# A change to a kernel

A Trainium2 kernel in raw Bass. Each change is traced through the code before it is run; then its result is given, and at the end why.

## The inputs

From the reference program:

~~~python
kernel_name = 'mk_gnn_resnorm_d2_gnn_r8_e5a633'
~~~

The reference program's inputs, by name, type and shape:

~~~text
x: float32 [6250, 256]
src: int32 [100000]
dst: int32 [100000]
L0_gnn_weight: float32 [512, 256]
L0_gnn_bias: float32 [256]
L1_gnn_W_gc: float32 [256, 256]
L1_gnn_b_gc: float32 [256]
L1_gnn_W_res: float32 [256, 256]
L1_gnn_b_res: float32 [256]
L1_gnn_Wg: float32 [256, 64]
L1_gnn_bg: float32 [64]
L1_gnn_w1: float32 [64, 256, 512]
L1_gnn_b1: float32 [64, 512]
L1_gnn_w2: float32 [64, 512, 256]
L1_gnn_b2: float32 [64, 256]
L1_gnn_gamma: float32 [256]
L1_gnn_beta: float32 [256]
~~~

## The kernel

This version passes the check below. Parts that the changes do not touch are left out, as marked.

~~~python
from contextlib import ExitStack
import concourse.bass as bass
from concourse import mybir
F32 = mybir.dt.float32
BF16 = mybir.dt.bfloat16
I32 = mybir.dt.int32
I16 = mybir.dt.int16
U8 = mybir.dt.uint8
F16 = mybir.dt.float16
U32 = mybir.dt.uint32
ALU = mybir.AluOpType
ACT = mybir.ActivationFunctionType
AX = mybir.AxisListType.X
P = 128
QUAD = 4
ROW = QUAD * P
WIN = 128
GROUP = 8
WINS = GROUP // QUAD
# ... lines 20 to 28 left out
SEVEN = 7
# ... lines 30 to 34 left out
def ds(start, size):
    return slice(start, start + size) if isinstance(start, int) else bass.ds(start, size)
def wait_count(eng, sem, count):
    if not isinstance(count, int) or count > 0:
        eng.wait_ge(sem, count)
def dense_plan():
    first, tile = [], 0
# ... lines 42 to 44 left out
    groups, used = [], [0, 0, 0]
# ... lines 46 to 61 left out
def in_pairs(eng, tiles, body):
    body(0, [0, 1])
    with eng.Fori(1, tiles // 2) as j:
        body(j, [2 * j, 2 * j + 1])
    if tiles % 2:
        body(tiles // 2, [tiles - 1])
def in_sevens(eng, tiles, body):
    n = tiles // SEVEN
    body(0, list(range(SEVEN)))
    with eng.Fori(1, n - 1) as j:
        body(j, [SEVEN * j + b for b in range(SEVEN)])
    body(n - 1, [SEVEN * (n - 1) + b for b in range(SEVEN)])
def gnn_kernel(nc, x, src, dst, w0, bias0, w_gc, b_gc, w_res, b_res, w_gate, b_gate,
               w1, b1, w2, b2, gamma, beta, out):
    N, D = x.shape
    EDGES = src.shape[0]
    NE, _, H = w1.shape
    DC = D // P
    HC = H // P
    NT = -(-N // P)
    LAST = N - (NT - 1) * P
    NWIN = -(-EDGES // (2 * GROUP * P)) * 2 * WINS
    ET = QUAD * NWIN
    IT = ET // (2 * GROUP)
    assert IT == NT and NT % 2 == 1 and NT % SEVEN == 0 and D == 2 * P and NE <= P
    TD, groups = dense_plan()
# ... lines 88 to 120 left out
        for st in range(ST + 1):
# ... lines 122 to 132 left out
    NG7 = NT // SEVEN
    CH = -(-NWIN // P)
    LASTROWS = NWIN - (CH - 1) * P
# ... lines 136 to 142 stand in the diff
    h_d = nc.dram_tensor("h_scratch", (NT * P, D), F32).ap()
# ... lines 144 to 150 stand in the diff
        def sem(name):
            return ctx.enter_context(nc.semaphore(name))
        acc = sb("acc", [P, DC, ACCW], F32)
        X = sb("X", [P, NT, D], F32)
        Y = sb("Y", [P, NT, D], F32)
# ... lines 156 to 163 left out
        gath = sb("gath", [P, 2, GROUP, D], F32)
# ... lines 165 to 173 left out
        iota_lo = sb("iota_lo", [P, P], BF16)
        iota_hi = sb("iota_hi", [P, NT], BF16)
# ... lines 176 to 190 stand in the diff
        HISTB = [banks[2][:, NT * k:NT * (k + 1)] for k in range(2)]
# ... lines 192 to 204 left out
        rows = yflat[0:1, 4 * cols + 8 * ET:]
# ... lines 206 to 210 left out
        gflat = gath[:, :, :, :].rearrange("p a k d -> p (a k d)")
        aflat = acc[:, :, :].rearrange("p c n -> p (c n)")
        at = [0]
        def carve(flat, n, pattern=None, dt=F32, **dims):
            a = flat[:, at[0]:at[0] + n]
            at[0] += n
            if dt is not F32:
                a = a.bitcast(dt)
            return a.rearrange(pattern, **dims) if pattern else a
# ... lines 220 to 229 left out
        at[0] = 4 * D + 2 * D
        G = SEVEN
        logit = carve(gflat, G * NE, "p (t e) -> p t e", t=G)
        top8 = carve(gflat, 8 * G, "p (t e) -> p t e", t=G)
# ... lines 234 to 236 left out
        before = carve(gflat, NE // 2, dt=BF16)
        both_sum = carve(gflat, NE)
        rank = carve(gflat, 2 * G)
# ... lines 240 to 246 stand in the diff
            .rearrange("p (t k e) -> p t k e", t=G, k=2)
        iota_e = carve(gflat, NE)
# ... lines 249 to 256 left out
        at[0] = 0
        w1_s = carve(aflat, 2 * DC * H, "p (b c h) -> p b c h", b=2, c=DC)
        w2_s = carve(aflat, 2 * HC * D, "p (b c d) -> p b c d", b=2, c=HC)
        b2_s = carve(aflat, 2 * D, "p (b d) -> p b d", b=2)
        xg_s = carve(aflat, 2 * D, "p (b d) -> p b d", b=2)
        xgT = carve(aflat, 2 * D, "p (b c n) -> p b c n", b=2, c=DC)
        hT = carve(aflat, 2 * H, "p (b c n) -> p b c n", b=2, c=HC)
# ... lines 264 to 281 stand in the diff
        at[0] = GROUP * D
        iota_far = carve(gflat, FARW)
# ... lines 284 to 290 left out
        const_set = sem("const_set")
# ... lines 292 to 307 left out
        dense_done = sem("dense_done")
# ... lines 309 to 315 stand in the diff
        hist_ready = sem("hist_ready")
# ... lines 317 to 319 left out
        x_in = [sem(f"x_in{k}") for k in range(SEVEN)]
        x_turned = sem("x_turned")
        xT_ready = sem("xT_ready")
# ... lines 323 to 331 stand in the diff
        sums_final = sem("sums_final")
# ... lines 333 to 336 left out
        far_mm = [sem(f"far_mm{k}") for k in range(2)]
# ... lines 338 to 344 stand in the diff
        sums_used = sem("sums_used")
# ... lines 346 to 351 left out
        rsqrt_asked = sem("rsqrt_asked")
        x2_ready = sem("x2_ready")
        x2_kept = sem("x2_kept")
        x2_stored = sem("x2_stored")
# ... lines 356 to 360 left out
        slots_ready = sem("slots_ready")
        route_step = sem("route_step")
# ... lines 363 to 367 left out
        bid_full = [sem(f"bid_full{b}") for b in range(2)]
        w1_full = [sem(f"w1_full{b}") for b in range(2)]
        w2_full = [sem(f"w2_full{b}") for b in range(2)]
        gid_step = sem("gid_step")
# ... lines 372 to 377 left out
        gelu_done = sem("gelu_done")
# ... lines 379 to 390 stand in the diff
        last_in = sem("last_in")
# ... lines 392 to 399 left out
        def spaced_wait(eng, s, count):
            if isinstance(count, int):
                wait_count(eng, s, count)
            else:
                eng.wait_ge(s, count)
                eng.sem_inc(spacer, 1)
        def parts(tiles):
            if isinstance(tiles[-1], int) and tiles[-1] == NT - 1:
                return [(0, 2, P, 0), (2, 2, P, 1), (4, 2, P, 2), (6, 1, LAST, 3)]
            return [(0, 2, P, 0), (2, 2, P, 1), (4, 3, P, 2)]
        def tile_rows(d, first, n, rows):
            return d[ds(first, n * rows), :].rearrange("(t p) d -> p t d", p=rows)
        def bcast(vec, n=P):
            return vec.rearrange("(a n) -> a n", a=1).to_broadcast([n, vec.shape[0]])
        def load_w2(eng, e, b, cond=None):
            eng.dma_start(w2_s[:, b, :, :], w2[ds(e, 1), :, :].rearrange(
                "a (c p) d -> p (a c) d", p=P), cond=cond).then_inc(w2_full[b], 16)
            eng.dma_start(b2_s[:, b, :], b2[ds(e, 1), :].to_broadcast([P, D]), cond=cond
                         ).then_inc(w2_full[b], 16)
# ... lines 419 to 423 left out
        def _(sp):
# ... lines 425 to 430 left out
            for vec, t, loaded in ((src, srcI, src_in), (dst, dstI, dst_in)):
                tv = t.rearrange("p (c e) -> p c e", c=CH)
                sp.dma_start(tv[0:n_full, CH - 1, :], vec[(CH - 1) * P * ROW:FULL * ROW]
                             .rearrange("(p e) -> p e", e=ROW)).then_inc(loaded, 16)
# ... lines 435 to 441 stand in the diff
            w0v = w0.rearrange("(c p) n -> p c n", p=P)
            load_x(0, SEVEN)
            sp.dma_start(w0_s[:, 0:DC, :], w0v[:, 0:DC, :]).then_inc(weights_in, 16)
            sp.dma_start(bias_s[:, :], bcast(bias0)).then_inc(weights_in, 16)
            sp.dma_start(wg_s[:, :, :], w_gate.rearrange("(c p) n -> p c n", p=P)).then_inc(weights_in, 16)
            sp.dma_start(bg_s[:, :], bcast(b_gate)).then_inc(weights_in, 16)
# ... lines 448 to 450 left out
            sp.dma_start(X[0:LAST, NT - 1, :], x[P * (NT - 1):N, :]).then_inc(x_in[SEVEN - 1], 16)
# ... lines 452 to 465 left out
            sp.dma_start(bias2_s[:, :], bcast(b_res)).then_inc(bias1_in, 16)
            sp.wait_ge(x_biased, NT)
            sp.dma_start(bias_s[:, :], bcast(b_gc)).then_inc(bias1_in, 16)
            sp.wait_ge(sums_mm, NT)
            sp.dma_start(w0_s[:, 0:DC, :], w_res.rearrange("(c p) n -> p c n", p=P)).then_inc(weights1_in, 16)
            def store_h(_, tiles):
                for first, n, _, k in parts(tiles):
                    sp.wait_ge(h_ready, tiles[first] + n)
# ... lines 474 to 479 left out
            load_back(1)
# ... lines 481 to 496 stand in the diff
                sp.dma_start(b1r_s[0:HC, b, :], b1[ds(e, 1), :].rearrange(
# ... lines 498 to 500 left out
            for b in range(2):
# ... lines 502 to 512 stand in the diff
            load_w1(e, 0, fresh)
# ... lines 514 to 520 stand in the diff
                    load_w1(e, 1 - b, fresh)
            for b in range(2):
                spaced_wait(sp, yo_stored[b], 16 * pairs)
# ... lines 524 to 537 stand in the diff
                    sp.dma_start(tile_rows(out, P * tiles[first], n, rows), X[0:rows, ds(tiles[first], n), :]
                                 ).then_inc(out_stored[k], 16)
            in_sevens(sp, NT, store_out)
            for k in range(4):
                sp.wait_ge(out_stored[k], 16 * (NG7 if k < 3 else 1))
        @block.gpsimd
        def _(pool):
            pool.memset(X[:, NT - 1, :], 1.0).then_inc(pads_set, 1)
# ... lines 546 to 548 left out
            pool.memset(ident[:, :], 0.0).then_inc(const_set, 1)
            pool.memset(ones_f[:, :], 1.0).then_inc(const_set, 1)
            pool.iota(iota_w[:, :], pattern=[[1, WIN]], base=0, channel_multiplier=0,
                      allow_small_or_imprecise_dtypes=True).then_inc(const_set, 1)
            pool.iota(iota_lo[:, :], pattern=[[1, P]], base=0, channel_multiplier=0,
                      allow_small_or_imprecise_dtypes=True).then_inc(const_set, 1)
            pool.iota(iota_code[:, :], pattern=[[1, CODES]], base=0, channel_multiplier=0,
                      allow_small_or_imprecise_dtypes=True).then_inc(const_set, 1)
            pool.iota(iota_hi[:, :], pattern=[[1, NT]], base=0, channel_multiplier=0,
                      allow_small_or_imprecise_dtypes=True).then_inc(const_set, 1)
            pool.wait_ge(const_set, 1)
# ... lines 560 to 568 stand in the diff
                    half, k = t // GROUP % 2, t % GROUP
# ... lines 570 to 573 left out
                    pool.indirect_dma_start(
                        out=gath[:, half, k, :], out_offset=None, in_=table,
                        in_offset=bass.IndirectOffsetOnAxis(ap=idx_t[:, TD + t:TD + t + 1], axis=0),
                    ).then_inc(gath_full[half * GROUP + k], 16)
            def far_gathers(L, table):
                pool.wait_ge(acc_step, acc_final[L])
                beyond = pool.value_load(flag_s[0:1, 0:1], min_val=0, max_val=ET * P)
                with pool.If(beyond > 0):
                    pool.iota(iota_far, pattern=[[1, FARW]], base=0, channel_multiplier=0,
                              allow_small_or_imprecise_dtypes=True).then_inc(far_const, 1)
# ... lines 584 to 610 left out
            pool.iota(iota_b, pattern=[[1, BL]], base=0, channel_multiplier=0,
                      allow_small_or_imprecise_dtypes=True).then_inc(route_const, 1)
# ... lines 613 to 618 left out
            pool.affine_select(out=upper, in_=upper, compare_op=ALU.is_gt, fill=0.0, base=0,
                               pattern=[[1, P]], channel_multiplier=-1).then_inc(route_const, 1)
            pool.affine_select(out=upto, in_=upto, compare_op=ALU.is_ge, fill=0.0, base=0,
                               pattern=[[1, NE]], channel_multiplier=-1).then_inc(route_const, 1)
            def store_slots(_, groups):
                for b, g in enumerate(groups):
                    spaced_wait(pool, slots_ready, g + 1)
                    for t in range(G):
# ... lines 627 to 642 stand in the diff
# ... lines 643 to 646 left out
            def blocks(j):
                for b in range(2):
                    blk = 2 * j + b
# ... lines 650 to 665 stand in the diff
            def scale_y(_, tiles):
# ... lines 667 to 671 left out
        def _(act):
# ... lines 673 to 686 left out
            def keep_panels(st):
                n = first_panel[st]
                code = QUAD * first_unit[st]
                for w, _, unit_parts in units_at[st]:
                    for slot, _, tiles, _, last in unit_parts:
                        code += tiles
                        if last:
# ... lines 694 to 699 left out
# ... lines 700 to 710 stand in the diff
                    if st + 1 < NT:
                        if (st + 1) % SEVEN == 0:
                            act.wait_ge(x_in[(st + 1) // SEVEN], 32 if st + 1 == NT - SEVEN else 16)
# ... lines 714 to 719 left out
            act.activation(rdeg[:, RS_OUT, :], rdeg[:, TMP, :], ACT.Sqrt).then_inc(sqrt_done, 1)
            act.wait_ge(sums_final, 1)
            def stage_first(i):
                spaced_wait(act, sums_mm, i - 1)
# ... lines 724 to 755 left out
            def stage_sums(tiles):
                for b, i in enumerate(tiles):
                    spaced_wait(act, sums_mm, NT + i - 1)
                    act.activation(sums_s[:, b, :, :], acc[:, :, ds(P * i, P)], ACT.Copy
                                   ).then_inc(sums_staged[b], 1)
            def keep_x2(tiles):
                for b, i in enumerate(tiles):
                    act.wait_ge(x2_turned, i + 1)
                    act.activation(x2T[:, b, :, :], banks[2 + b][:, 0:D].rearrange("p (c n) -> p c n", c=DC),
                                   ACT.Copy).then_inc(x2T_ready, 1)
                for b, i in enumerate(tiles):
                    spaced_wait(act, x2_ready, i + 1)
                    act.activation(Y[:, ds(i, 1), :].rearrange("p a d -> p (a d)"), x2_s[:, b, :], ACT.Copy
# ... lines 769 to 785 stand in the diff
# ... lines 786 to 792 left out
            def hidden(j):
                for b in range(2):
# ... lines 795 to 797 left out
                    spaced_wait(act, yo_ready, blk + 1)
# ... lines 799 to 802 left out
            def square_y(_, tiles):
                for b, i in enumerate(tiles):
                    spaced_wait(act, var_mm, i + 1 - SEVEN)
                    spaced_wait(act, centred, i + 1)
# ... lines 807 to 815 stand in the diff
            pe.wait_ge(const_set, 7)
            for n, (t, made) in enumerate(((srcF, 1), (srcF, 1), (dstF, 2), (dstF, 2))):
# ... lines 818 to 904 left out
            def step(L, st):
                e = hist_first[st] if L == 0 else HU + first_unit[st]
                if L == 0:
                    pe.wait_ge(hist_ready, e + 1)
                    degrees(e)
                    e += 1
                n = TD * L + QUAD * first_unit[st]
                p = NPAN * L + first_panel[st]
                lo, hi = slices_at[st][1:]
                chunks = 1 + sum(len(unit[2]) for unit in units_at[st])
                k = 1
                dense(L, st, lo, lo + (hi - lo) // chunks)
                for _, _, unit_parts in units_at[st]:
                    pe.wait_ge(hist_ready, e + 1)
                    for part in unit_parts:
                        build(L, n, p, e, part)
                        p += part[4]
                        dense(L, st, lo + (hi - lo) * k // chunks, lo + (hi - lo) * (k + 1) // chunks)
                        k += 1
                    if L == 0:
                        degrees(e)
                    n += QUAD
                    e += 1
                if st < NT:
                    turn_x(L, st)
                if L == 0:
                    pe.wait_ge(hist_ready, e + 1)
                    degrees(e)
                sums(L, st)
                if st < NT:
                    prep(L, st)
# ... lines 936 to 950 left out
                def body(pair, tiles):
                    for b, i in enumerate(tiles):
                        pe.wait_ge(sums_staged[b], L * ((NT + 1 - b) // 2) + pair + 1)
                        wait_count(pe, x2_ready if L else sums_used, i - 1)
                        for c in range(DC):
                            last = pe.matmul(banks[b][:, 0:D], sums_s[:, b, c, :], w[:, c0 + c, :],
                                             start=(c == 0), stop=(c == DC - 1))
                        last.then_inc(sums_mm, 1)
# ... lines 959 to 1040 left out
            def product2(blk, n_before, b):
                wait_count(pe, yo_ready, blk - 1)
                pe.wait_ge(w2_full[b], 32 * (n_before + 1))
# ... lines 1044 to 1057 left out
                    product2(blk, j, b)
# ... lines 1059 to 1076 stand in the diff
            def link(ins):
                steps[0] += 1
                ins.then_inc(dve_step, 1)
                dve.wait_ge(dve_step, steps[0])
# ... lines 1081 to 1085 left out
            dve.sem_inc(tabs_made, 1)
            dve.wait_ge(dst_in, 3 * 16)
            link(v.tensor_copy(dstF, dstI))
            dve.sem_inc(tabs_made, 1)
            link(v.tensor_reduce(wmin, dstF.rearrange("p (c e) -> p c e", c=2 * CH), AX, ALU.min))
            link(v.tensor_scalar(wmin, wmin, float(N - 1), None, ALU.min))
            dve.sem_inc(tabs_made, 1)
# ... lines 1093 to 1137 left out
            dve.sem_inc(tabs_made, 1)
# ... lines 1139 to 1144 left out
            link(v.tensor_copy(lohi_t[:, 2, :], dstN.bitcast(I32)))
            dve.wait_ge(flag_summed, 1)
# ... lines 1147 to 1153 stand in the diff
                    dve.wait_ge(pairs_done, GROUP // 2 * (g - 1))
                v.tensor_tensor(onehot[:, st % 2, :, :],
                                iota_w[:, :].unsqueeze(1).to_broadcast([P, GROUP, WIN]),
                                rel_t[:, GROUP * st:GROUP * (st + 1)].unsqueeze(2)
                                .to_broadcast([P, GROUP, WIN]), ALU.is_equal).then_inc(onehot_ready, 1)
# ... lines 1159 to 1307 left out
            def row_norm(roots):
                me, ve, mo, vo = (stats[:, :, k] for k in (1, 2, 4, 5))
                v.tensor_tensor(row_t[:, SUM, :], me, mo, ALU.add)
                v.tensor_tensor(row_t[:, VAR, :], ve, vo, ALU.add)
                link(v.tensor_tensor(row_t[:, DIFF, :], me, mo, ALU.subtract))
                link(v.tensor_tensor(row_t[:, DIFF, :], row_t[:, DIFF, :], row_t[:, DIFF, :], ALU.mult))
                link(v.scalar_tensor_tensor(row_t[:, VAR, :], row_t[:, DIFF, :], D / 4.0, row_t[:, VAR, :],
                                            ALU.mult, ALU.add))
                link(v.tensor_scalar(row_t[:, VAR, :], row_t[:, VAR, :], 1.0 / D, LN_EPS, ALU.mult, ALU.add))
                dve.sem_inc(rsqrt_asked, 1)
                dve.wait_ge(sqrt_done, roots)
                link(v.reciprocal(row_t[:, RSTD, :], row_t[:, RSTD, :]))
                link(v.scalar_tensor_tensor(row_t[:, NMR, :], row_t[:, SUM, :], -0.5, row_t[:, RSTD, :],
                                            ALU.mult, ALU.mult))
# ... lines 1322 to 1334 left out
            def step1(st):
                u = first_unit[st]
                code = TD + QUAD * u
                for k, (w, t, unit_parts) in enumerate(units_at[st]):
                    src_one_hots(u + k, t)
                    code_one_hots(1, u + k, t)
                    if k == 0:
# ... lines 1342 to 1346 left out
                        else:
                            for j in range(4):
                                dve.wait_ge(h_stored[j], 16 * (NG7 if j < 3 else 1))
# ... lines 1350 to 1362 left out
            add_windows(1, ST - 1)
# ... lines 1364 to 1370 stand in the diff
                    wait_count(dve, x2_turned, i - 1)
# ... lines 1372 to 1375 left out
            def step(g, n, ins, spaced=False):
                ins.then_inc(route_step, 1)
                (spaced_wait if spaced else wait_count)(dve, route_step, STEPS * g + n)
            def choose(g, half):
                dve.wait_ge(logit_mm, G * (g + 1))
                step(g, 1, v.tensor_tensor(
                    logit, banks[4 + half][:, 0:G * NE].rearrange("p (t e) -> p t e", t=G),
                    bg_s[:, :].unsqueeze(1).to_broadcast([P, G, NE]), ALU.add), spaced=True)
# ... lines 1384 to 1389 stand in the diff
            def mark(g):
                step(g, 4, v.tensor_copy(top2f.rearrange("p (t k) -> p t k", k=2), top8i[:, :, 0:2]))
# ... lines 1392 to 1398 stand in the diff
                    step(g, 7, v.tensor_tensor(both[0:LAST, G - 1, :], pick[0:LAST, G - 1, 0, :],
                                               pick[0:LAST, G - 1, 1, :], ALU.add))
                else:
                    dve.sem_inc(route_step, 1)
                    step(g, 7, v.tensor_tensor(both, pick[:, :, 0, :], pick[:, :, 1, :], ALU.add))
                dve.sem_inc(both_ready, 1)
            def place(s, g, half):
# ... lines 1406 to 1411 left out
                v.tensor_reduce(both_sum, both.rearrange("p t e -> p e t"), AX, ALU.add)
                v.scalar_tensor_tensor(slotf, top2f, float(CAP), rank, ALU.mult, ALU.add)
# ... lines 1414 to 1422 stand in the diff
                for q in range(0, n, 2):
# ... lines 1424 to 1437 left out
                if len(groups) == 1:
                    choose(2 * s, 0)
                    mark(2 * s)
# ... lines 1441 to 1448 stand in the diff
            link(v.tensor_scalar(cnt[0:NE, 1:2].bitcast(I32), cnt[0:NE, 1:2].bitcast(I32), 7, None,
                                 ALU.arith_shift_right))
            link(v.tensor_copy(cnt[0:NE, 2:3], cnt[0:NE, 1:2].bitcast(I32)))
            dve.sem_inc(blk_step, 1)
# ... lines 1453 to 1455 left out
            dve.sem_inc(blk_step, 1)
# ... lines 1457 to 1470 left out
            link(v.tensor_tensor(blk_new[:, 2:BL], blk_row[0:1, 1, 2:BL], blk_row[0:1, 0, 2:BL], ALU.mult))
            link(v.tensor_scalar(cnt[0:1, 4:5], banks[2][0:1, 0:1], 3.0, 1.0, ALU.max, ALU.add))
# ... lines 1473 to 1492 stand in the diff
                v.tensor_copy(xgT[:, b, :, :], banks[b][:, 0:D].rearrange("p (c n) -> p c n", c=DC)
                              ).then_inc(xgT_ready, 1)
            def copy_b1(blk, b):
                dve.wait_ge(b1_turned, blk + 1)
                wait_count(dve, gelu_done, HC * (blk - 1) if not isinstance(blk, int) or blk > 1 else 0)
                v.tensor_copy(b1T[:, b, :], banks[b][:, D:D + HC]).then_inc(b1T_ready, 1)
            def blocks(j):
                for b in range(2):
                    blk = 2 * j + b
# ... lines 1502 to 1512 stand in the diff
            copy_xT(1, 1)
            row_ids(2, 1, 0)
            copy_b1(0, 0)
# ... lines 1516 to 1534 stand in the diff
                for b, i in enumerate(tiles):
                    v.tensor_tensor(Y[:, ds(i, 1), :], Y[:, ds(i, 1), :], mean_s.unsqueeze(1), ALU.subtract
                                    ).then_inc(centred, 1)
            in_sevens(dve, NT, centre)
# ... lines 1539 to 1545 stand in the diff
            dve.sem_inc(scale_ready, 1)
            def final_sum(group, tiles):
# ... lines 1548 to 1551 left out
                for b, i in enumerate(tiles):
                    dve.wait_ge(beta_added, i + 1)
                    if b < BY_POOL:
                        dve.wait_ge(scaled, BY_POOL * group + b + 1)
                    else:
                        dve.wait_ge(own_scaled, own * group + b - BY_POOL + 1)
                    v.tensor_tensor(X[:, ds(i, 1), :], X[:, ds(i, 1), :], Y[:, ds(i, 1), :], ALU.add
                                    ).then_inc(summed, 1)
                for b, i in enumerate(tiles):
                    spaced_wait(dve, summed, i + 1)
                    v.bn_stats(stats[:, ds(i, 1), :].rearrange("p a s -> p (a s)"),
# ... lines 1563 to 1569 stand in the diff
# ... lines 1570 to 1595 left out
~~~

## The check

Each version is built for the chip and then run in the instruction-level simulator with its race detector on. The run must end, and the outputs must be finite and agree with the reference within bounds. A version can fail by a data race, a semaphore race, a deadlock, NaN or inf, wrong values, a read of memory that it has not written, or a refusal by the build. The simulator fills memory that was never written with NaN and refuses most reads of bytes that still belong to an earlier tile. The race detector takes semaphore waits and drains, with what follows from them, as order. Queue order serves between TensorE's matmuls and transposes, except in the row-tile case below; on another engine it does not order a compute instruction's write after an earlier compute instruction's read, whatever the distance. It also counts as data races, when nothing orders them, two engines on one PSUM bank and 32-partition quadrant, reads included; two matmuls from different row tiles of one tiling mode into one bank and quadrant; and two Pool instructions in which different Q7 cores both read or both write the same 16 partitions, the cores being counted from each operand's start partition. A wait on an engine's compute instruction covers its earlier compute instructions. Most reads of SBUF or PSUM bytes last written under another tensor's name are refused, padding included.

## Change 1, to the kernel above

~~~diff
--- before.py
+++ after.py
@@ -136,7 +136,7 @@
     ACCW = NT * P + WIN - 16
     assert ACCW >= N + WIN and ACCW >= NT * P
     ASSIGN = 2 * N
-    YROWS = 2 * NT * P
+    YROWS = (NT + 1) * P
     SLOTS = NE * CAP
     MAXBLK = NE + ASSIGN // P
     BL = -(-(MAXBLK + 8) // 8) * 8
@@ -144,7 +144,7 @@
     x2_d = nc.dram_tensor("x2_scratch", (NT * P, D), F32).ap()
     y_d = nc.dram_tensor("y_scratch", (YROWS, D), F32).ap()
     y01_d = nc.dram_tensor("y01_scratch", (NT * P, D), F32).ap()
-    slot_d = nc.dram_tensor("slot_scratch", (SLOTS + P, 1), I32).ap()
+    slot_d = nc.dram_tensor("slot_scratch", (SLOTS + P, 2), I32).ap()
     with ExitStack() as ctx:
         def sb(name, shape, dt):
             return ctx.enter_context(nc.sbuf_tensor(name, shape, dt))
@@ -176,15 +176,15 @@
         bias_s = sb("bias_s", [P, D], F32)
         bias2_s = sb("bias2_s", [P, D], F32)
         ys = bias2_s
-        zero_s = sb("zero_s", [P, D], F32)
+        beta_s = sb("beta_s", [P, D], F32)
         bg_s = sb("bg_s", [P, NE], F32)
         rdeg = sb("rdeg", [P, 6, NT], F32)
         DEG_IN, DEG_OUT, R_IN, RS_IN, RS_OUT, TMP = range(6)
         flag_s = sb("flag_s", [1, 1], I32)
         small = sb("small", [P, 8], F32)
         ones_f = sb("ones_f", [P, P], F32)
-        ids_t = sb("ids_t", [P, NT, 2], I32)
-        vals_t = sb("vals_t", [P, NT, 2], F32)
+        ids_t = sb("ids_t", [P, NT], I32)
+        pad_row = sb("pad_row", [P, 1], F32)
         blk_n = sb("blk_n", [1, 1], I32)
         banks = [ctx.enter_context(nc.psum_tensor(f"bank{i}", [P, 512], F32)) for i in range(8)]
         WINB = banks[0:2]
@@ -240,7 +240,11 @@
         slotf = carve(gflat, 2 * G)
         overf = carve(gflat, 2 * G)
         slot_s = carve(gflat, 4 * G, "p (b t k) -> p b t k", b=2, t=G, dt=I32)
-        ids_s = carve(gflat, 4 * G, "p (b t k) -> p b t k", b=2, t=G, dt=I32)
+        entry_f = carve(gflat, 8 * G, "p (b t k e) -> p b t k e", b=2, t=G, k=2)
+        entry_s = gflat[:, at[0] - 8 * G:at[0]].bitcast(I32).rearrange("p (b t k e) -> p b t k e", b=2, t=G, k=2)
+        gap = carve(gflat, 2 * G, "p (b t) -> p b t", b=2)
+        odds = carve(gflat, 2 * G, "p (b t) -> p b t", b=2)
+        den = carve(gflat, G)
         pick = oh_lo[:, :, :, :, :].rearrange("p a s t n -> p (a s t n)").bitcast(F32)[:, 0:2 * G * NE] \
             .rearrange("p (t k e) -> p t k e", t=G, k=2)
         prod = onehot[:, :, :, :].rearrange("p a k w -> p (a k w)")[:, 0:2 * G * NE] \
@@ -264,18 +268,17 @@
         yo_s = carve(aflat, 2 * D, "p (b d) -> p b d", b=2)
         b1r_s = carve(aflat, 2 * P, "p (b n) -> p b n", b=2)
         b1T = carve(aflat, 2 * HC, "p (b c) -> p b c", b=2)
-        bids_all = carve(aflat, BL, dt=I32)
+        gates_all = carve(aflat, 2 * BL, "p (n e) -> p n e", e=2)
+        bids_all = aflat[:, at[0] - 2 * BL:at[0]].bitcast(I32).rearrange("p (n e) -> p n e", e=2)
         bids_s = carve(aflat, 2, dt=I32)
         gid_s = carve(aflat, 2, dt=I32)
-        tmp_s = carve(aflat, 4)
-        ya_s = carve(aflat, SEVEN * D, "p (b d) -> p b d", b=SEVEN)
-        yb_s = carve(aflat, SEVEN * D, "p (b d) -> p b d", b=SEVEN)
-        sq_s = ya_s
+        b2g_s = carve(aflat, 2 * D, "p (b d) -> p b d", b=2)
+        sq_s = carve(aflat, SEVEN * D, "p (b d) -> p b d", b=SEVEN)
         mean_s = carve(aflat, D)
         scale_s = carve(aflat, D)
         bn_s = carve(aflat, 2 * D, "p (b d) -> p b d", b=2)
         assert at[0] <= DC * ACCW
-        fill = gath[:, 1, :, :].rearrange("p k d -> p (k d)")[:, 0:(SLOTS + P) // P].bitcast(I32)
+        fill = gath[:, 1, :, :].rearrange("p k d -> p (k d)")[:, 0:2 * (SLOTS + P) // P].bitcast(I32)
         FARW = 448
         NFAR = NT * P // FARW
         assert NFAR * FARW == NT * P and FARW <= 512 and FARW <= GROUP * WIN
@@ -309,7 +312,6 @@
         ys_stored = sem("ys_stored")
         y_back = sem("y_back")
         x_biased = sem("x_biased")
-        table_fill = sem("table_fill")
         spacer = sem("spacer")
         pairs_done = sem("pairs_done")
         onehot_ready = sem("onehot_ready")
@@ -323,9 +325,7 @@
         prep_mm = sem("prep_mm")
         prep_done = sem("prep_done")
         xs_ready = sem("xs_ready")
-        bias1_ready = sem("bias1_ready")
         bias1_in = sem("bias1_in")
-        hist_read = sem("hist_read")
         sqrt_done = sem("sqrt_done")
         norms_done = sem("norms_done")
         norms_ready = sem("norms_ready")
@@ -338,7 +338,10 @@
         far_step = [sem(f"far_step{k}") for k in range(2)]
         fill_set = sem("fill_set")
         slots_cleared = sem("slots_cleared")
-        y_cleared = sem("y_cleared")
+        y_begun = sem("y_begun")
+        gap_ready = sem("gap_ready")
+        odds_ready = sem("odds_ready")
+        b2g_ready = sem("b2g_ready")
         deg_ready = sem("deg_ready")
         sums_staged = [sem(f"sums_staged{b}") for b in range(2)]
         sums_mm = sem("sums_mm")
@@ -379,12 +382,8 @@
         mm2_done = sem("mm2_done")
         yo_ready = sem("yo_ready")
         yo_stored = [sem(f"yo_stored{b}") for b in range(2)]
-        experts_done = sem("experts_done")
-        y_full = [sem(f"y_full{k}") for k in range(4)]
-        ya_added = sem("ya_added")
-        yb_added = sem("yb_added")
+        y_full = [[sem(f"y_full{p}_{k}") for k in range(4)] for p in range(2)]
         mean_mm = sem("mean_mm")
-        mean_ready = sem("mean_ready")
         centred = sem("centred")
         sq_ready = sem("sq_ready")
         var_mm = sem("var_mm")
@@ -435,7 +434,7 @@
                 sp.dma_start(tv[n_full:n_full + 1, CH - 1, 0:REST],
                              vec[FULL * ROW:EDGES].rearrange("(p e) -> p e", p=1)
                              ).then_inc(loaded, 16)
-            sp.wait_ge(fill_set, 2)
+            sp.wait_ge(fill_set, 1)
             sp.dma_start(slot_d.rearrange("(p s) a -> p (s a)", p=P), fill).then_inc(slots_cleared, 16)
             def load_x(k, n):
                 sp.dma_start(X[:, SEVEN * k:SEVEN * k + n, :], tile_rows(x, P * SEVEN * k, n, P)).then_inc(x_in[k], 16)
@@ -481,16 +480,19 @@
             def store_x2(_, tiles):
                 for b, i in enumerate(tiles):
                     sp.wait_ge(x2_kept, i + 1)
-                    sp.dma_start(x2_d[ds(P * i, P), :], Y[:, ds(i, 1), :].rearrange("p a d -> p (a d)")
-                                 ).then_inc(x2_stored, 16)
+                    for d, stored in ((x2_d, x2_stored), (y_d, y_begun)):
+                        sp.dma_start(d[ds(P * i, P), :], Y[:, ds(i, 1), :].rearrange("p a d -> p (a d)")
+                                     ).then_inc(stored, 16)
             in_pairs(sp, NT, store_x2)
+            sp.dma_start(y_d[NT * P:YROWS, :], Y[:, 0, :]).then_inc(y_begun, 16)
             sp.wait_ge(blocks_ready, 1)
             pairs = sp.value_load(blk_n[0:1, 0:1], min_val=2, max_val=(BL - 8) // 2)
             for b in range(2):
                 sp.wait_ge(slots_stored[b], 32 * G * ((NG7 + 1 - b) // 2))
             def load_ids(blk, b):
                 first = sp.value_load(blk_s[0:1, ds(blk, 1)], min_val=0, max_val=SLOTS)
-                sp.dma_start(bids_all[:, ds(blk, 1)], slot_d[ds(first, P), :]).then_inc(bid_full[b], 16)
+                sp.dma_start(bids_all[:, ds(blk, 1), :].rearrange("p a e -> p (a e)"), slot_d[ds(first, P), :]
+                             ).then_inc(bid_full[b], 16)
             def load_w1(e, b, cond=None):
                 sp.dma_start(w1_s[:, b, :, :], w1[ds(e, 1), :, :].rearrange(
                     "a (c p) h -> p (a c) h", p=P), cond=cond).then_inc(w1_full[b], 16)
@@ -502,11 +504,10 @@
                 e = sp.value_load(blk_e[0:1, b:b + 1], min_val=0, max_val=NE - 1)
                 load_w1(e, b)
                 load_w2(sp, e, b)
-            sp.wait_ge(y_cleared, 16 * NT)
             sp.dma_start(bias2_s[:, :], bcast(gamma)).then_inc(last_in, 16)
-            sp.dma_start(zero_s[:, :], bcast(beta)).then_inc(last_in, 16)
+            sp.dma_start(beta_s[:, :], bcast(beta)).then_inc(last_in, 16)
             for blk in (2, 3):
-                sp.wait_ge(gid_step, 3 * (blk - 1))
+                sp.wait_ge(gid_step, blk - 1)
                 load_ids(blk, blk % 2)
             e, fresh = weights_of(sp, 2)
             sp.wait_ge(mm1_done, HC)
@@ -514,7 +515,7 @@
             with sp.Fori(0, pairs) as j:
                 for b in range(2):
                     blk = 2 * j + b
-                    spaced_wait(sp, gid_step, 3 * (blk + 3))
+                    spaced_wait(sp, gid_step, blk + 3)
                     load_ids(blk + 4, b)
                     e, fresh = weights_of(sp, blk + 3)
                     spaced_wait(sp, mm1_done, HC * (blk + 2))
@@ -524,14 +525,11 @@
                 spaced_wait(sp, bid_full[b], 16 * (pairs + 2))
                 spaced_wait(sp, w1_full[b], 32 * (pairs + 2 - b))
                 spaced_wait(sp, w2_full[b], 32 * (pairs + 1))
-            def load_y(_, tiles):
-                for first, n, rows, k in parts(tiles):
-                    i = tiles[first]
-                    wait_count(sp, yb_added, i + n - SEVEN)
-                    for y_s, row in ((ya_s, P * i), (yb_s, N + P * i)):
-                        sp.dma_start(y_s[0:rows, first:first + n, :], tile_rows(y_d, row, n, rows)
-                                     ).then_inc(y_full[k], 16)
-            in_sevens(sp, NT, load_y)
+            for g in range(NG7):
+                wait_count(sp, mean_mm, SEVEN * (g - 1))
+                for first, n, rows, k in parts(range(SEVEN * g, SEVEN * (g + 1))):
+                    i = SEVEN * g + first
+                    sp.dma_start(Y[0:rows, i:i + n, :], tile_rows(y_d, P * i, n, rows)).then_inc(y_full[g % 2][k], 16)
             def store_out(_, tiles):
                 for first, n, rows, k in parts(tiles):
                     sp.wait_ge(out_ready, tiles[first] + n)
@@ -560,9 +558,9 @@
             pool.affine_select(out=ident[:, :], in_=ident[:, :], compare_op=ALU.not_equal, fill=1.0,
                                base=0, pattern=[[-1, P]], channel_multiplier=1).then_inc(const_set, 1)
             pool.memset(fill, ASSIGN).then_inc(fill_set, 1)
-            pool.memset(zero_s[:, :], 0.0).then_inc(fill_set, 1)
-            pool.iota(ids_t[:, :, :], pattern=[[P, NT], [N, 2]], base=0, channel_multiplier=1
-                      ).then_inc(const_set, 1)
+            pool.iota(ids_t[:, :], pattern=[[P, NT]], base=0, channel_multiplier=1).then_inc(const_set, 1)
+            pool.iota(pad_row[:, :], pattern=[[0, 1]], base=NT * P, channel_multiplier=1,
+                      allow_small_or_imprecise_dtypes=True).then_inc(const_set, 1)
             pool.wait_ge(slots_cleared, 16)
             def layer(L, table):
                 for t in range(ET - TD):
@@ -627,16 +625,16 @@
                         rows = LAST if isinstance(g, int) and G * g + t == NT - 1 else P
                         for k in range(2):
                             pool.indirect_dma_start(
-                                out=slot_d, in_=ids_s[0:rows, b, t, k:k + 1], in_offset=None,
+                                out=slot_d, in_=entry_s[0:rows, b, t, k, :], in_offset=None,
                                 out_offset=bass.IndirectOffsetOnAxis(ap=slot_s[0:rows, b, t, k:k + 1], axis=0),
                                 bounds_check=SLOTS - 1, oob_is_err=False).then_inc(slots_stored[b], 16)
             in_pairs(pool, NG7, store_slots)
             pool.wait_ge(blocks_ready, 1)
             pool.wait_ge(x2_stored, 16 * NT)
             pairs = pool.value_load(blk_n[0:1, 0:1], min_val=2, max_val=(BL - 8) // 2)
-            pool.wait_ge(y_cleared, 16 * NT)
+            pool.wait_ge(y_begun, 16 * (NT + 1))
             def gather_rows(blk, b):
-                spaced_wait(pool, gid_step, 3 * (blk + 1))
+                spaced_wait(pool, gid_step, blk + 1)
                 pool.indirect_dma_start(
                     out=xg_s[:, b, :], out_offset=None, in_=x2_d,
                     in_offset=bass.IndirectOffsetOnAxis(ap=gid_s[:, b:b + 1], axis=0)).then_inc(xg_full[b], 16)
@@ -650,16 +648,18 @@
                     spaced_wait(pool, xg_turned, blk + 2)
                     gather_rows(blk + 3, 1 - b)
                     spaced_wait(pool, yo_ready, blk + 1)
+                    spaced_wait(pool, yo_stored[1 - b], 16 * (j + b))
                     pool.indirect_dma_start(
                         out=y_d, in_=yo_s[:, b, :], in_offset=None,
                         out_offset=bass.IndirectOffsetOnAxis(ap=bids_s[:, b:b + 1], axis=0),
-                        bounds_check=ASSIGN - 1, oob_is_err=False).then_inc(yo_stored[b], 16)
-            with pool.Fori(0, pairs) as j:
+                        compute_op=ALU.add).then_inc(yo_stored[b], 16)
+            blocks(0)
+            with pool.Fori(1, pairs) as j:
                 blocks(j)
             pool.wait_ge(last_in, 32)
             def add_beta(_, tiles):
                 for b, i in enumerate(tiles):
-                    pool.tensor_tensor(X[:, ds(i, 1), :], X[:, ds(i, 1), :], zero_s[:, :].unsqueeze(1), ALU.add
+                    pool.tensor_tensor(X[:, ds(i, 1), :], X[:, ds(i, 1), :], beta_s[:, :].unsqueeze(1), ALU.add
                                        ).then_inc(beta_added, 1)
             in_pairs(pool, NT, add_beta)
             pool.wait_ge(scale_ready, 1)
@@ -700,11 +700,7 @@
                             n += 1
             act.wait_ge(x_in[0], 16)
             copy_xs(0, 0)
-            act.wait_ge(fill_set, 2)
             for st in range(ST):
-                if st < NT:
-                    act.dma_start(y_d[2 * P * st:2 * P * (st + 1), :].rearrange("(p r) d -> p r d", p=P),
-                                  zero_s[:, :].unsqueeze(1).to_broadcast([P, 2, D])).then_inc(y_cleared, 16)
                 keep_panels(st)
                 if st < NT:
                     turned_x(0, st)
@@ -769,17 +765,24 @@
                                    ).then_inc(x2_kept, 1)
                 ahead = [i + 4 for i in tiles]
                 stage_sums([i for i in ahead if not isinstance(i, int) or i < NT])
+            def odds_of(g, half):
+                spaced_wait(act, gap_ready, g + 1)
+                spaced_wait(act, slots_ready, g - 1)
+                act.activation(odds[:, half, :], gap[:, half, :], ACT.Exp).then_inc(odds_ready, 1)
+            def keep_route(s, groups):
+                n = G * len(groups)
+                for q in range(0, n, 2):
+                    if q == 4 and not (isinstance(s, int) and s == 0):
+                        odds_of(2 * s - 1, 1)
+                    if q == G + 5:
+                        odds_of(2 * s, 0)
+                    keep_x2([2 * G * s + t for t in (q, q + 1) if t < n])
+                if len(groups) == 1:
+                    odds_of(2 * s, 0)
             act.wait_ge(sums_final, 2)
             stage_sums([0, 1])
             stage_sums([2, 3])
-            keep_x2([0, 1])
-            with act.Fori(1, NT // 2 - 2) as j:
-                keep_x2([2 * j, 2 * j + 1])
-            for j in (NT // 2 - 2, NT // 2 - 1):
-                keep_x2([2 * j, 2 * j + 1])
-            keep_x2([NT - 1])
-            act.wait_ge(rsqrt_asked, 2)
-            act.activation(vals_t[:, :, 1:2], vals_t[:, :, 1:2], ACT.Exp).then_inc(sqrt_done, 1)
+            in_pairs(act, NG7, keep_route)
             act.wait_ge(blocks_ready, 1)
             pairs = act.value_load(blk_n[0:1, 0:1], min_val=2, max_val=(BL - 8) // 2)
             def gelus(blk, b):
@@ -807,9 +810,9 @@
                     act.activation(sq_s[:, b, :], Y[:, ds(i, 1), :].rearrange("p a d -> p (a d)"), ACT.Square
                                    ).then_inc(sq_ready, 1)
             in_sevens(act, NT, square_y)
+            act.wait_ge(rsqrt_asked, 2)
+            act.activation(bn_s[:, 1, :], bn_s[:, 0, :], ACT.Sqrt).then_inc(sqrt_done, 1)
             act.wait_ge(rsqrt_asked, 3)
-            act.activation(bn_s[:, 1, :], bn_s[:, 0, :], ACT.Sqrt).then_inc(sqrt_done, 1)
-            act.wait_ge(rsqrt_asked, 4)
             act.activation(row_t[:, RSTD, :], row_t[:, VAR, :], ACT.Sqrt).then_inc(sqrt_done, 1)
         @block.tensor
         def _(pe):
@@ -1059,18 +1062,21 @@
             experts(0)
             with pe.Fori(1, pairs) as j:
                 experts(j)
-            def col_sums(bank, data, ready, done):
-                def body(_, tiles):
-                    for b, i in enumerate(tiles):
-                        rows = LAST if isinstance(i, int) and i == NT - 1 else P
-                        pe.wait_ge(ready, i + 1)
-                        pe.matmul(bank[:, 0:D], ones_f[0:rows, :], data(b, i)[0:rows, :],
-                                  start=isinstance(i, int) and i == 0, stop=isinstance(i, int) and i == NT - 1
-                                  ).then_inc(done, 1)
-                return body
-            in_sevens(pe, NT, col_sums(banks[0], lambda b, i: Y[:, ds(i, 1), :].rearrange("p a d -> p (a d)"),
-                                       yb_added, mean_mm))
-            in_sevens(pe, NT, col_sums(banks[1], lambda b, i: sq_s[:, b, :], sq_ready, var_mm))
+            def col_sum(bank, data, i, done):
+                rows = LAST if isinstance(i, int) and i == NT - 1 else P
+                pe.matmul(bank[:, 0:D], ones_f[0:rows, :], data[0:rows, :],
+                          start=isinstance(i, int) and i == 0, stop=isinstance(i, int) and i == NT - 1
+                          ).then_inc(done, 1)
+            for g in range(NG7):
+                for first, n, _, k in parts(range(SEVEN * g, SEVEN * (g + 1))):
+                    pe.wait_ge(y_full[g % 2][k], 16 * (g // 2 + 1 if k < 3 else 1))
+                    for i in range(SEVEN * g + first, SEVEN * g + first + n):
+                        col_sum(banks[0], Y[:, i, :], i, mean_mm)
+            def sums_sq(_, tiles):
+                for b, i in enumerate(tiles):
+                    pe.wait_ge(sq_ready, i + 1)
+                    col_sum(banks[1], sq_s[:, b, :], i, var_mm)
+            in_sevens(pe, NT, sums_sq)
         @block.vector
         def _(dve):
             steps = [0]
@@ -1147,7 +1153,7 @@
             link(v.tensor_copy(flag_s[:, :], banks[1][0:1, 0:1]))
             dve.sem_inc(win_set, 1)
             dve.wait_ge(weights_in, 4 * 16)
-            dve.wait_ge(const_set, 8)
+            dve.wait_ge(const_set, 9)
             def one_hots(L, st):
                 g = ST * L + st
                 if g >= 2:
@@ -1364,7 +1370,7 @@
             far_windows(1)
             dve.wait_ge(route_const, 9)
             dve.wait_ge(y_back, 32 * SEVEN)
-            STEPS = 13
+            STEPS = 15
             def make_x2(tiles):
                 for b, i in enumerate(tiles):
                     dve.wait_ge(sums_mm, NT + i + 1)
@@ -1384,6 +1390,7 @@
                 for t in range(G):
                     last = v.max(top8[:, t, :], logit[:, t, :])
                 step(g, 2, last, spaced=True)
+                v.tensor_tensor(gap[:, half, :], top8[:, :, 1], top8[:, :, 0], ALU.subtract).then_inc(gap_ready, 1)
                 for t in range(G):
                     last = v.max_index(top8i[:, t, :], top8[:, t, :], logit[:, t, :])
                 step(g, 3, last)
@@ -1392,7 +1399,6 @@
                 step(g, 5, v.tensor_tensor(pick.rearrange("p t k e -> p (t k) e"),
                                            iota_e.unsqueeze(1).to_broadcast([P, 2 * G, NE]),
                                            top2f.unsqueeze(2).to_broadcast([P, 2 * G, NE]), ALU.is_equal))
-                v.tensor_copy(vals_t[:, ds(G * g, G), :], top8[:, :, 0:2])
                 if isinstance(g, int) and g == NG7 - 1:
                     v.tensor_tensor(both[:, 0:G - 1, :], pick[:, 0:G - 1, 0, :], pick[:, 0:G - 1, 1, :], ALU.add)
                     step(g, 6, v.memset(both[:, G - 1, :], 0.0))
@@ -1414,9 +1420,15 @@
                 step(g, 10, v.tensor_scalar(overf, rank, float(CAP), float(OVER), ALU.is_ge, ALU.mult))
                 step(g, 11, v.tensor_tensor(before, before, both_sum, ALU.add))
                 spaced_wait(dve, slots_stored[half], 32 * G * s)
-                v.tensor_copy(ids_s[:, half, :, :], ids_t[:, ds(G * g, G), :]).then_inc(route_step, 1)
-                step(g, 13, v.tensor_tensor(slot_s[:, half, :, :].rearrange("p t k -> p (t k)"), slotf, overf,
-                                            ALU.add))
+                for k in range(2):
+                    last = v.tensor_copy(entry_s[:, half, :, k, 0], ids_t[:, ds(G * g, G)])
+                last.then_inc(route_step, 1)
+                v.tensor_tensor(slot_s[:, half, :, :].rearrange("p t k -> p (t k)"), slotf, overf, ALU.add)
+                spaced_wait(dve, odds_ready, g + 1)
+                step(g, 13, v.tensor_scalar(den, odds[:, half, :], 1.0, None, ALU.add))
+                step(g, 14, v.reciprocal(entry_f[:, half, :, 0, 1], den))
+                step(g, 15, v.tensor_tensor(entry_f[:, half, :, 1, 1], odds[:, half, :], entry_f[:, half, :, 0, 1],
+                                            ALU.mult))
                 dve.sem_inc(slots_ready, 1)
             def route(s, groups):
                 n = G * len(groups)
@@ -1441,8 +1453,6 @@
                     place(s, 2 * s, 0)
             in_pairs(dve, NG7, route)
             dve.sem_inc(blk_step, 1)
-            link(v.tensor_tensor(vals_t[:, :, 1:2], vals_t[:, :, 1:2], vals_t[:, :, 0:1], ALU.subtract))
-            dve.sem_inc(rsqrt_asked, 1)
             dve.wait_ge(blk_mm, 1)
             link(v.tensor_scalar(cnt[0:NE, 0:1], banks[4][0:NE, 0:1], float(CAP), float(P - 1), ALU.min, ALU.add))
             link(v.tensor_copy(cnt[0:NE, 1:2].bitcast(I32), cnt[0:NE, 0:1]))
@@ -1473,20 +1483,12 @@
             link(v.tensor_copy(cnt[0:1, 5:6].bitcast(I32), cnt[0:1, 4:5]))
             link(v.tensor_scalar(blk_n[:, :], cnt[0:1, 5:6].bitcast(I32), 1, None, ALU.arith_shift_right))
             dve.sem_inc(blocks_ready, 1)
-            dve.wait_ge(sqrt_done, 3)
-            link(v.tensor_scalar(vals_t[:, :, 0:1], vals_t[:, :, 1:2], 1.0, None, ALU.add))
-            link(v.reciprocal(vals_t[:, :, 0:1], vals_t[:, :, 0:1]))
-            link(v.tensor_tensor(vals_t[:, :, 1:2], vals_t[:, :, 1:2], vals_t[:, :, 0:1], ALU.mult))
             pairs = dve.value_load(blk_n[0:1, 0:1], min_val=2, max_val=(BL - 8) // 2)
             def row_ids(blk, n_before, b):
                 dve.wait_ge(bid_full[b], 16 * (n_before + 1))
                 spaced_wait(dve, xg_turned, blk - 1)
-                v.tensor_scalar(tmp_s[:, 0:1], bids_all[:, ds(blk, 1)], float(N), float(-N), ALU.is_ge, ALU.mult
-                                ).then_inc(gid_step, 1)
-                spaced_wait(dve, gid_step, 3 * blk + 1)
-                v.tensor_tensor(tmp_s[:, 1:2], bids_all[:, ds(blk, 1)], tmp_s[:, 0:1], ALU.add).then_inc(gid_step, 1)
-                dve.wait_ge(gid_step, 3 * blk + 2)
-                v.tensor_scalar(gid_s[:, b:b + 1], tmp_s[:, 1:2], float(N - 1), None, ALU.min).then_inc(gid_step, 1)
+                v.tensor_scalar(gid_s[:, b:b + 1], bids_all[:, ds(blk, 1), 0:1].rearrange("p a e -> p (a e)"),
+                                float(N - 1), None, ALU.min).then_inc(gid_step, 1)
             def copy_xT(blk, b):
                 dve.wait_ge(xg_turned, blk + 1)
                 wait_count(dve, mm1_done, HC * (blk - 1) if not isinstance(blk, int) or blk > 1 else 0)
@@ -1502,11 +1504,16 @@
                     row_ids(blk + 3, j + 1 + b, 1 - b)
                     copy_b1(blk + 1, 1 - b)
                     copy_xT(blk + 2, b)
+                    spaced_wait(dve, w2_full[b], 32 * (j + 1))
+                    gate = gates_all[:, ds(blk, 1), 1:2].rearrange("p a e -> p (a e)")
+                    v.tensor_scalar(b2g_s[:, b, :], b2_s[:, b, :], gate, None, ALU.mult).then_inc(b2g_ready, 1)
                     spaced_wait(dve, yo_stored[b], 16 * j)
-                    v.tensor_copy(bids_s[:, b:b + 1], bids_all[:, ds(blk, 1)])
+                    v.tensor_scalar(bids_s[:, b:b + 1], bids_all[:, ds(blk, 1), 0:1].rearrange("p a e -> p (a e)"),
+                                    pad_row[:, 0:1], None, ALU.min)
+                    spaced_wait(dve, b2g_ready, blk + 1)
                     dve.wait_ge(mm2_done, blk + 1)
-                    v.tensor_tensor(yo_s[:, b, :], banks[6 + b][:, 0:D], b2_s[:, b, :], ALU.add
-                                    ).then_inc(yo_ready, 1)
+                    v.scalar_tensor_tensor(yo_s[:, b, :], banks[6 + b][:, 0:D], gate, b2g_s[:, b, :],
+                                           ALU.mult, ALU.add).then_inc(yo_ready, 1)
             row_ids(0, 0, 0)
             row_ids(1, 0, 1)
             copy_xT(0, 0)
@@ -1516,19 +1523,6 @@
             blocks(0)
             with dve.Fori(1, pairs) as j:
                 blocks(j)
-            def add_experts(group, tiles):
-                for first, n, _, k in parts(tiles):
-                    dve.wait_ge(y_full[k], 32 * (group + 1 if k < 3 else 1))
-                    for which, y_s, before_it, done in ((0, ya_s, None, ya_added), (1, yb_s, ya_added, yb_added)):
-                        for b in range(first, first + n):
-                            i = tiles[b]
-                            yi = Y[:, ds(i, 1), :].rearrange("p a d -> p (a d)")
-                            if before_it:
-                                dve.wait_ge(before_it, i + 1)
-                            v.scalar_tensor_tensor(yi, y_s[:, b, :],
-                                                   vals_t[:, ds(i, 1), which:which + 1].rearrange("p a b -> p (a b)"),
-                                                   yi, ALU.mult, ALU.add).then_inc(done, 1)
-            in_sevens(dve, NT, add_experts)
             dve.wait_ge(mean_mm, NT)
             link(v.tensor_scalar(mean_s, banks[0][:, 0:D], 1.0 / N, None, ALU.mult))
             def centre(_, tiles):
@@ -1539,7 +1533,7 @@
             dve.wait_ge(var_mm, NT)
             link(v.tensor_scalar(bn_s[:, 0, :], banks[1][:, 0:D], 1.0 / N, BN_EPS, ALU.mult, ALU.add))
             dve.sem_inc(rsqrt_asked, 1)
-            dve.wait_ge(sqrt_done, 4)
+            dve.wait_ge(sqrt_done, 3)
             link(v.reciprocal(bn_s[:, 1, :], bn_s[:, 1, :]))
             dve.wait_ge(last_in, 32)
             link(v.tensor_tensor(scale_s, bn_s[:, 1, :], bias2_s[:, :], ALU.mult))
@@ -1563,7 +1557,7 @@
                                X[:, ds(i, 1), :].rearrange("p a d -> p (a d)")).then_inc(stats2, 1)
             in_sevens(dve, NT, final_sum)
             dve.wait_ge(stats2, NT)
-            row_norm(5)
+            row_norm(4)
             def norm_out(p, tiles):
                 for b, i in enumerate(tiles):
                     xi = X[:, ds(i, 1), :].rearrange("p a d -> p (a d)")
~~~

### Trace

1. Hunks in order.
 - `YROWS` becomes `(NT + 1) * P`, and `slot_d` gets 2 columns.
 - `zero_s` becomes `beta_s`, `ids_t` is [P, NT], `vals_t` goes, `pad_row` [P,1] arrives.
 - gflat gains `entry_f`/`entry_s`, `gap`, `odds`, `den`. aflat gains `gates_all`/`bids_all` pairs and `b2g_s`, and loses `tmp_s`, `ya_s`, `yb_s`. `fill` doubles.
 - Semaphores: `y_begun`, `gap_ready`, `odds_ready`, `b2g_ready` and two banks of `y_full` arrive; `y_cleared`, `ya_added`, `yb_added` and unused ones go.
 - SP: x2 is stored twice, `gid_step` counts once per block, and Y is reloaded from `y_d`.
 - Pool: a ninth `const_set`, two-word slot scatter, `compute_op=ALU.add` with a chained wait.
 - ACT: clearing is gone, `keep_route` has Exp per group, root counts drop by one.
 - PE: the mean sums wait on `y_full`.
 - DVE: `STEPS = 15`, gates in the entries, scaled expert output, `add_experts` removed.

2. Shapes. `entry_f` holds 2·7·2·2 = 56 = 8G columns, and `gflat[:, at[0] - 8 * G:at[0]]` is taken right after the carve, so both views coincide. `gap` and `odds` are 14, `den` 7. Against the removed 28, growth is 63 columns. The full carve is partly unprinted, so its end is not summed. In aflat, BL + 4 + 14D becomes 2BL + 9D, which is smaller, and the assert still guards it. `fill` has 2(SLOTS+P)/P columns, equal to the `p (s a)` view.

3. Constants. `const_set` now gets ident, ones, iota_w, iota_lo, iota_code, iota_hi, select = 7, then ids_t 8 and pad_row 9. DVE waits 9; PE keeps 7, which covers ident. `fill_set` has one increment and SP waits 1. The new `pad_row` is thus written before its DVE read.

4. Are route steps still counted right? Steps 1 to 11 are untouched. The last entry copy increments to 12. `slot_s` has no increment, but `step(g, 13, …)` on `den` waits 15g+13 and covers it. Steps 14 and 15 follow, each waited, before `slots_ready`. The next group starts at 15(g+1)+1. The removed `vals_t` copy carried no increment. `gap` reads `top8` after step 2's wait; its read is covered by step 3's wait before `top8` is rewritten.

5. Can `gap` or `odds` be overwritten too early? ACT waits `slots_ready, g - 1`, so group g-2 has finished reading `odds[:, half]`. DVE rewrites `gap[:, half]` in choose(g), and place(g-2) waited `odds_ready, g - 1`. Single-buffered `top2f` and `both` force place(g-2) before mark(g-1). `entry_f` is rewritten only after `slots_stored[half]` at 32·G·s, and each group makes 14 DMAs of 16 = 32G.

6. Does ACT's placement deadlock? ACT does odds_of(2s-1) before keeping q=4, with tiles up to 14s+3 kept; group 2s-1 ends at 14s-1, so its logits do not need the blocked tiles. For 2s it stops at q=12, and that group ends at 14s+6. The DVE positions of choose and place inside the q loop are left out, so this stays the uncertain spot; nothing printed makes a cycle. Tail s = NG7//2: q=4 handles the odd group, q=6 keeps NT-1 alone, then odds_of(2s, 0). `ahead` in the register trips reaches at most NT-8+4, below NT. Pair parity holds since 14s is even.

7. Root counts. With the Exp gone, `rsqrt_asked` runs 1 (first norm), 2 (bn), 3 (final), and ACT waits 2 and 3. `sqrt_done` then reads 3 for bn and 4 in `row_norm(4)`. These match.

8. Block ids. row_ids gives one increment. Load of blk 2 waits 1, blk 3 waits 2; load blk+4 waits blk+3, meaning row_ids(blk+2) is done. Gather(blk) waits blk+1. `gid_s[b]` is protected by `xg_turned, blk - 1`. Every count is the old one divided by 3.

9. Are padded slots safe? They hold 2N in both words. The row becomes min(2N, NT·P+p). With N > (NT-1)P and NT at least 7, 2N exceeds NT·P+P, so each partition has its own pad row, inside YROWS. The gate is a tiny subnormal, finite. Real ids are below N, and one expert receives a token once, so rows in a block are unique, as the Trainium skill's DMA page demands of an accumulating scatter. CAP is not printed; block alignment is unchanged.

10. Do two accumulates overlap? That page warns that another write landing between an accumulate's read and write is lost. blk 0: wait 0. blk 1: `yo_stored[0]` at 16. blk 2 (j=1, b=0): `yo_stored[1]` at 16. blk 3: `yo_stored[0]` at 32. Each wait is for exactly the preceding block, so all form a chain. The seed is complete: NT tiles plus the pad rows give 16(NT+1), and Pool waits for that number. The pad seed reads `Y[:, 0, :]`, written before `x2_kept`.

11. Output step. `b2g_s[:, b]` is rewritten after the yo instruction of blk-2 read it. DVE queue order does not count. `w2_full[b]` at 32(j+1) requires the reload of `b2_s[b]`, which waits for that same yo instruction, signalled by `yo_ready`; ACT prints `spaced_wait(act, yo_ready, blk + 1)`, though the load call beneath is unprinted. The b2g read-after-write has `b2g_ready, blk + 1`. `bids_s` and `yo_s` follow `yo_stored[b]` at 16j. The combining instruction has one PSUM tensor, one SBUF tensor and a [P,1] fp32 gate: legal. The value is gate·mm + gate·b2, the old product.

12. Reload. SP passes both `yo_stored` at 16·pairs, hence all accumulates and all earlier x2 stores. Groups 0 and 1 load at once on separate semaphores; group 2 waits `mean_mm` 7, by when PE has passed group 0's waits. PE waits 16(g//2+1), and k=3 occurs once. The removed `yb_added` wait also kept PE off bank 0 while DVE copied xgT from it. The chain yo_ready, scatter, `yo_stored`, load, `y_full` covers the last copy_xT, which DVE issues before the last yo instruction. Centring waits `mean_mm, NT`, after all loads. Rows past LAST keep stored x2 and stay out of the sums.

13. Removing `y_cleared` frees no reader: `beta_s` has no other printed user, and `bias2_s` is loaded after `blocks_ready`.

14. Weighing. No printed line yields a fault. The riskiest access is the accumulating scatter into `y_d`; it is closed by `spaced_wait(pool, yo_stored[1 - b], 16 * (j + b))` and `y_begun`. Remaining doubt lies in the unprinted route positions and w2 reload. The forecast is a pass.

Verdict before the run: it passes the check (chance of passing: 79 in 100).

### Result

The version passed the check.

## Why change 1 passed

A near version failed with a semaphore race:

~~~text
SemaphoreRace: PE (I-18379) waits for semaphore $234 y_full0 >= 16, which can be met by SP (I-806) (incremented it to 16) and also by SP (I-828) (incremented it to 32): on hardware the wait may pass after either.
~~~

From that version to this one (the hunks that bear on the fault; 3 others are left out):

~~~diff
--- before.py
+++ after.py
@@ -386,8 +383,6 @@
         yo_ready = sem("yo_ready")
         yo_stored = [sem(f"yo_stored{b}") for b in range(2)]
-        experts_done = sem("experts_done")
-        y_full = [sem(f"y_full{k}") for k in range(4)]
+        y_full = [[sem(f"y_full{p}_{k}") for k in range(4)] for p in range(2)]
         mean_mm = sem("mean_mm")
-        mean_ready = sem("mean_ready")
         centred = sem("centred")
         sq_ready = sem("sq_ready")
@@ -531,9 +526,9 @@
                 spaced_wait(sp, w1_full[b], 32 * (pairs + 2 - b))
                 spaced_wait(sp, w2_full[b], 32 * (pairs + 1))
-            def load_y(_, tiles):
-                for first, n, rows, k in parts(tiles):
-                    i = tiles[first]
-                    sp.dma_start(Y[0:rows, ds(i, n), :], tile_rows(y_d, P * i, n, rows)).then_inc(y_full[k], 16)
-            in_sevens(sp, NT, load_y)
+            for g in range(NG7):
+                wait_count(sp, mean_mm, SEVEN * (g - 1))
+                for first, n, rows, k in parts(range(SEVEN * g, SEVEN * (g + 1))):
+                    i = SEVEN * g + first
+                    sp.dma_start(Y[0:rows, i:i + n, :], tile_rows(y_d, P * i, n, rows)).then_inc(y_full[g % 2][k], 16)
             def store_out(_, tiles):
                 for first, n, rows, k in parts(tiles):
@@ -1073,10 +1068,9 @@
                           start=isinstance(i, int) and i == 0, stop=isinstance(i, int) and i == NT - 1
                           ).then_inc(done, 1)
-            def sums_y(group, tiles):
-                for first, n, _, k in parts(tiles):
-                    pe.wait_ge(y_full[k], 16 * (group + 1 if k < 3 else 1))
-                    for i in tiles[first:first + n]:
-                        col_sum(banks[0], Y[:, ds(i, 1), :].rearrange("p a d -> p (a d)"), i, mean_mm)
-            in_sevens(pe, NT, sums_y)
+            for g in range(NG7):
+                for first, n, _, k in parts(range(SEVEN * g, SEVEN * (g + 1))):
+                    pe.wait_ge(y_full[g % 2][k], 16 * (g // 2 + 1 if k < 3 else 1))
+                    for i in range(SEVEN * g + first, SEVEN * g + first + n):
+                        col_sum(banks[0], Y[:, i, :], i, mean_mm)
             def sums_sq(_, tiles):
                 for b, i in enumerate(tiles):
~~~

The easiest place to break was the reload of Y from `y_d`. Before the change, `wait_count(sp, yb_added, i + n - SEVEN)` stood ahead of each load and paced SP. The near version loaded every group into one `y_full[k]` with no wait. Its message shows that failure: PE waits for `y_full0 >= 16`, which I-806 (to 16) or I-828 (to 32) can meet. Only the k = 0 loads increment `y_full0`, once per group, so these are the loads of groups 0 and 1.

The deciding rule comes from the message and agrees with the Trainium skill's DMA page: two DMAs in flight must not share a semaphore when a wait asks for less than the sum of their increments, because early engine completions of the later one can fill the count.

This version uses `y_full[g % 2][k]` and `wait_count(sp, mean_mm, SEVEN * (g - 1))`. Groups 0 and 1 fly on different semaphores. Group 2 reuses the first set only at `mean_mm` 7. PE raises that only after passing all its group 0 waits, so group 0's loads have landed. PE then waits for 16 * (2 // 2 + 1) = 32. Group 3 waits for 14, which is past group 1. `NG7` is odd, so the last group has an even g, and k = 3 is used once, on the even set, with a wait of 16.

The trace in hindsight. The forecast was right. Step 12 decided it: separate semaphores for groups 0 and 1, and "group 2 waits `mean_mm` 7". It did not name the shared-semaphore fault that this pacing prevents, but its reason is the one that closes it. Step 10 rightly closed the other large risk, with waits of 0, 16, 16 and 32 for blocks 0 to 3. Step 6 rested on the left-out placing of `choose` and `place`; step 5 leaned on that order too. Step 11 rested on the unprinted weight reload under ACT's `yo_ready` wait. Step 2 left the gflat total unsummed. The pass settles these for the checker: the build accepted the space, and the run ended with no race reported. A chip run is not run.

To carry over. When a change removes the wait that paced repeated DMA loads, check that no two loads in flight share a semaphore on which a wait asks for the first load alone, and that each reuse of such a semaphore waits for proof that the earlier load has landed or that the consumer has passed its wait on it.
